# Attention, a gated recurrent scan over time, and a mixture-of-experts feed-forward

A Trainium2 kernel in raw Bass, and a series of changes to it. Each change is traced through the code, then its result is given.

The first part runs attention per batch and leaves the residual stream in `x2T`. The second part walks eight blocks of 64 time steps: TensorE computes three gate products into PSUM banks `RB`, `ZB` and `NB`, VectorE folds them and updates the state, and ScalarE supplies the sigmoids and the tanh. While block `blk` is scanned, the feed-forward of block `blk - 1` is threaded through the steps as 50 hidden chunks (`up`, `gate`, `products`, `high_half`, `low_half`, `down`), and a tail after the loops handles the last block. GpSimd copies states and, inside the block loop, forms the low halves of `hid`, while SP loads weights and gate inputs. Within each part, explicit semaphores order the engines against each other, several of them starting with a credit of one.

## The inputs

The reference program's inputs, by name, type and shape:

~~~text
x: float32 [4, 512, 512]
cond_2048: float32 [4, 512]
L0_attn_wq: float32 [512, 512]
L0_attn_wk: float32 [128, 512]
L0_attn_wv: float32 [128, 512]
L0_attn_wo: float32 [512, 512]
L0_cond2_W_ih: float32 [512, 1536]
L0_cond2_W_hh: float32 [512, 1536]
L0_cond2_b_ih: float32 [1536]
L0_cond2_b_hh: float32 [1536]
L0_ffn_gate_w: float32 [16, 512]
L0_ffn_w1: bfloat16 [16, 352, 512]
L0_ffn_w2: bfloat16 [16, 512, 352]
L0_ffn_w3: bfloat16 [16, 352, 512]
L0_ffn_sw1: bfloat16 [704, 512]
L0_ffn_sw2: bfloat16 [512, 704]
L0_ffn_sw3: bfloat16 [704, 512]
~~~

## The kernel

This version passes the check below. Parts that the changes do not touch are left out, as marked.

~~~python
from contextlib import ExitStack
import concourse.bass as bass
from concourse import mybir
P = 128
B, S, D = 4, 512, 512
NKV, G, HD = 8, 4, 16
E, TOPI, SI = 16, 352, 704
KT = D // P
ST = S // P
QT = NKV * G // 4
M3 = 3 * D // P
TB = 64
NBLK = S // TB
TOK = B * TB
ROWS = E * TOPI + SI
NCH = -(-ROWS // P)
PAIRS = TB // 2
SHARED, LOW = 32, 64
HALF = 2.0 ** 15
QS = 2.0 ** -4
CREDIT = 1
COLS, HALFC = 32, 16
ALU = mybir.AluOpType
ACT = mybir.ActivationFunctionType
AX = mybir.AxisListType
F32 = mybir.dt.float32
F16 = mybir.dt.float16
BF16 = mybir.dt.bfloat16
def build(nc, a):
    with ExitStack() as ctx:
        def keep(name, shape, dt):
            return ctx.enter_context(nc.sbuf_tensor(name, shape, dt))
        ps = ctx.enter_context(nc.psum_tensor("ps", [P, 8, 512], F32))
        x2T = keep("x2T", [P, KT, B, S], F32)
        whh = keep("whh", [P, 2, KT, 3 * D], F16)
        bias = keep("bias", [P, 2, M3], F32)
        gi_dram = nc.dram_tensor("gi_scratch", (NBLK, P, M3, B, TB), F32, kind="Internal").ap()
        nc.disable_value_cache = True
        attention(nc, a, ps, x2T, whh, bias, gi_dram)
        scan_and_ffn(nc, a, ps, x2T, whh, bias, gi_dram)
def attention(nc, a, ps, x2T, whh, bias, gi_dram):
    with ExitStack() as ctx:
        def sb(name, shape, dt):
            return ctx.enter_context(nc.sbuf_tensor(name, shape, dt))
        def sem(name):
            return ctx.enter_context(nc.semaphore(name))
# ... lines 47 to 94 left out
        JOBS = G0 + M3
        LOWS = KT + 2 + QT
        GROUPS = QT * ST * 2
# ... lines 98 to 100 left out
        def job_bank(n):
            return ps[:, 4 + n % 2, :]
        @block.sync
        def _(sp):
# ... lines 105 to 112 left out
            for n, (w, _s, size) in enumerate(pieces):
                sp.wait_ge(w_free, 2 + n)
                sp.dma_start(stage[:, 0:size], w).then_inc(w_in, 16)
            with sp.Fori(0, B) as b:
                sp.wait_ge(x2_done, b * KT + CREDIT)
                sp.dma_start(xT[:], a["xT"][bass.ds(b, 1)].rearrange("o (k p) s -> p (o k) s", p=P)).then_inc(x_in, 16)
# ... lines 119 to 125 left out
        @block.gpsimd
        def _(pool):
            nc.gpsimd.memset(ones[:], 1.0).then_inc(ones_set, 1)
            nc.gpsimd.memset(va[:], 1.0).then_inc(ready, 1)
            nc.gpsimd.memset(nmT[:], 0.0).then_inc(ready, 1)
            with pool.Fori(0, B) as b:
                pool.wait_ge(hat_done, b + 1)
                pool.wait_ge(job_done, b * JOBS + CREDIT)
                pool.sem_inc(passed, 1)
                nc.gpsimd.tensor_copy(pairW[:, 0], dist[:]).then_inc(hat_hi, 1)
                for t in range(QT):
                    pool.wait_ge(on_done, b * QT + t + 1 + CREDIT)
                    pool.sem_inc(passed, 1)
                    nc.gpsimd.tensor_copy(pairO[:, 0, t], on[:, t % 2]).then_inc(o_hi, 1)
                    pool.wait_ge(o_hi, b * QT + t + 1)
                    nc.gpsimd.tensor_tensor(pairO[:, 1, t], on[:, t % 2], pairO[:, 0, t], ALU.subtract).then_inc(o_lo, 1)
        @block.scalar
# ... lines 143 to 198 left out
        def _(dve):
# ... lines 200 to 209 left out
            for n, (w, sg, size) in enumerate(pieces):
                dve.wait_ge(w_sign, n + 1)
                nc.vector.tensor_reduce(sums[:, n:n + 1], stage[:, 0:size], AX.X, ALU.add,
                                        apply_absolute_value=True).then_inc(w_free, 1)
            dve.wait_ge(w_free, 6)
            nc.vector.tensor_copy(wsc[:], sums[:]).then_inc(summed, 1)
# ... lines 216 to 219 left out
            def link(ins):
                setup[0] += 1
                ins.then_inc(dve_step, 1)
                dve.wait_ge(dve_step, setup[0])
# ... lines 224 to 229 left out
            FIRST = setup[0]
            STEPS = 2 + 2 * QT
            with dve.Fori(0, B) as b:
                done = [0]
                def step(ins):
                    done[0] += 1
                    ins.then_inc(dve_step, 1)
                    dve.wait_ge(dve_step, b * STEPS + FIRST + done[0])
                dve.wait_ge(x_in, b * 32 + 32)
                step(nc.vector.tensor_scalar(grid[:], grid[:], 1.0, 0.5, ALU.add, ALU.mult))
                step(nc.vector.tensor_scalar(grid[:], grid[:], float(D - 1), 0.0, ALU.mult, ALU.max))
                nc.vector.tensor_scalar(grid[:], grid[:], float(D - 1), None, ALU.min).then_inc(grid_done, 1)
                dve.wait_ge(x_hi, b + 1)
                nc.vector.tensor_tensor(pairX[:, 1], xT[:], pairX[:, 0], ALU.subtract).then_inc(x_lo, 1)
# ... lines 244 to 266 left out
                dve.wait_ge(max_done, (b + 1) * GROUPS)
                nc.vector.tensor_scalar(nm[:], mx[:], -1.0, None, ALU.mult).then_inc(nm_done, 1)
                dve.wait_ge(nm_turned, b + 1)
                nc.vector.tensor_copy(nmT[0:32, :], ps[0:32, 6, 0:S // 2].bitcast(F16)).then_inc(nmT_done, 1)
                for t in range(QT):
# ... lines 272 to 276 left out
                    if t >= 2:
                        dve.wait_ge(o_lo, b * QT + t - 1)
                    nc.vector.tensor_tensor(on[:, t % 2], po, rec, ALU.mult).then_inc(on_done, 1)
                    dve.wait_ge(on_done, b * QT + t + 1 + CREDIT)
                for n in range(KT):
                    dve.wait_ge(job_done, b * JOBS + O0 + n + 1 + CREDIT)
                    nc.vector.scalar_tensor_tensor(out=x2T[:, n, bass.ds(b, 1), :].rearrange("p o s -> p (o s)"),
                                                   in0=job_bank(O0 + n), scalar=cs[:, 1:2], in1=xT[:, n],
                                                   op0=ALU.mult, op1=ALU.add).then_inc(x2_done, 1)
                for n in range(KT):
                    dve.wait_ge(x2_hi, b * KT + n + 1)
# ... lines 288 to 291 left out
        def _(pe):
            pe.sem_inc(job_done, CREDIT)
            pe.wait_ge(summed, 1)
            pe.wait_ge(ones_set, 1)
            pe.matmul(ps[:, 7, 0:4], ones[:], wsc[:], start=True, stop=True).then_inc(total, 1)
            pe.wait_ge(ready, 4)
            pe.wait_ge(const_in, 6 * 16)
            with pe.Fori(0, B) as b:
                def open_job(n):
# ... lines 301 to 311 left out
                    else:
                        pe.wait_ge(gi_done, b * M3 + last - G0 + 1 + CREDIT)
                def product(out, pairs, last_sem=None):
                    for i, (l, r) in enumerate(pairs):
                        mm = pe.matmul(out, l, r, start=(i == 0), stop=(i == len(pairs) - 1))
                    return mm
# ... lines 318 to 406 left out
def scan_and_ffn(nc, a, ps, x2T, whh, bias, gi_dram):
    with ExitStack() as ctx:
        def sb(name, shape, dt):
            return ctx.enter_context(nc.sbuf_tensor(name, shape, dt))
        def sem(name):
            return ctx.enter_context(nc.semaphore(name))
# ... lines 413 to 433 left out
        sg = sb("sg", [P, 2, TOK], F32)
        up1 = sb("up1", [P, TOK], F32)
        up2 = sb("up2", [P, TOK], F32)
        hidf = sb("hidf", [P, TOK], F32)
        hid = sb("hid", [P, 2, TOK], F16)
        xo = sb("xo", [P, KT, B, TB], F32)
# ... lines 440 to 442 left out
        identf = sb("identf", [P, P], F32)
        zero = sb("zero", [P, 512], F16)
        logit = sb("logit", [P, 2, E], F32)
        score = sb("score", [P, 2, E], F32)
# ... lines 447 to 461 left out
        wsb_done = sem("wsb_done")
        sg_done, gated, hidf_done, hid_hi, hid_lo, hid_zero = (
            sem("sg_done"), sem("gated"), sem("hidf_done"), sem("hid_hi"), sem("hid_lo"), sem("hid_zero"))
        hf_ready, logit_done, logit_ready, scored, rstep = (
            sem("hf_ready"), sem("logit_done"), sem("logit_ready"), sem("scored"), sem("rstep"))
# ... lines 467 to 469 left out
        RB, ZB, NB, WB, YB, LB = 0, 1, 2, 4, 5, 7
        UB = (3, LB)
        hi, lo = hcur[:, :, 0:B], hcur[:, :, HALFC:HALFC + B]
        def parts_of(tile):
            return tile.rearrange("p k (s c) -> p k c s", c=HALFC)[:, :, 0:B]
        DOWNS = NCH + 1
        NINIT = 5
        FIRST_UP = 1
        GATED0 = 3
        GI_HALF = TB // 2
        LEAD, LAST = 2, PAIRS - 1
        MID = PAIRS // 2 - 1
        CEND = LEAD + NCH // 2
        block = ctx.enter_context(nc.Block())
        @block.sync
        def _(sp):
# ... lines 486 to 490 left out
            def gi_half(blk, half):
                t = slice(half * GI_HALF, (half + 1) * GI_HALF)
                sp.dma_start(gi[:, :, :, t], gi_dram[bass.ds(blk, 1), :, :, :, t].rearrange("o p m b t -> p (o m) b t")).then_inc(gi_in[half], 16)
            def w13_load(f, k, u):
                sp.wait_ge(up_done, f * NCH + k + CREDIT)
                sp.dma_start(w13[:, u], a["w13"][bass.ds(k, 1)].rearrange("o p (w k i) -> p (o w) k i", w=2, k=KT)).then_inc(w13_in[u], 16)
            def w2_load(f, k, u):
                sp.wait_ge(down_done, f * DOWNS + k + CREDIT)
                sp.dma_start(w2[:, u], a["w2"][bass.ds(k, 1)].rearrange("o p d -> p (o d)")).then_inc(w2_in[u], 16)
            def chunks(f):
                w13_load(f, 0, 0)
                with sp.Fori(0, NCH // 2 - 1) as i:
                    w13_load(f, 2 * i + 1, 1)
                    w2_load(f, 2 * i, 0)
                    w13_load(f, 2 * i + 2, 0)
                    w2_load(f, 2 * i + 1, 1)
                w13_load(f, NCH - 1, 1)
                w2_load(f, NCH - 2, 0)
                w2_load(f, NCH - 1, 1)
            gi_half(0, 0)
            gi_half(0, 1)
            sp.wait_ge(h_ready, GI_HALF + 1)
            gi_half(1, 0)
            with sp.Fori(1, NBLK - 1) as blk:
                sp.wait_ge(h_ready, blk * TB + 1)
                gi_half(blk, 1)
                chunks(blk - 1)
                sp.wait_ge(h_ready, blk * TB + GI_HALF + 1)
                gi_half(blk + 1, 0)
            sp.wait_ge(h_ready, (NBLK - 1) * TB + 1)
            gi_half(NBLK - 1, 1)
            chunks(NBLK - 2)
            chunks(NBLK - 1)
            sp.wait_ge(out_done, 16 * NBLK + 16)
        @block.gpsimd
        def _(pool):
            pool.sem_inc(copied, CREDIT)
            pool.sem_inc(hid_lo, CREDIT)
            nc.gpsimd.memset(hcur[:], 0.0).then_inc(h_zero, 1)
            nc.gpsimd.memset(turn[:], 0.0).then_inc(h_zero, 1)
            nc.gpsimd.memset(dwT[:], 0.0).then_inc(dwT_zero, 1)
            nc.gpsimd.memset(w2[:], 0.0).then_inc(init, 1)
            nc.gpsimd.memset(zero[:], 0.0).then_inc(init, 1)
            pool.wait_ge(h_zero, 2)
            def gates(t, u):
                nc.gpsimd.tensor_copy(turn[:, u, :, :, 3 * HALFC:3 * HALFC + B].rearrange("p g k b -> p (g k) b"),
                                      gi[:, :, :, bass.ds(t, 1)].rearrange("p m b t -> p m (b t)")).then_inc(gates_set, 1)
            def copy_states(g, t):
                pool.wait_ge(h_ready, g + 2)
                pool.sem_inc(passed, 1)
                nc.gpsimd.tensor_copy(hb[:, :, :, :, bass.ds(t, 1)].rearrange("p s k b t -> p k s (b t)"),
                                      hcur[:].rearrange("p k (s c) -> p k s c", c=HALFC)[:, :, :, 0:B]).then_inc(copied, 1)
            def low_half(c):
                pool.wait_ge(hid_hi, c + 1)
                nc.gpsimd.tensor_tensor(hid[:, 1], hidf[:], hid[:, 0], ALU.subtract).then_inc(hid_lo, 1)
            def steps(blk, i0, i1, chunk):
                with pool.Fori(i0, i1) as i:
                    for u in range(2):
                        gates(2 * i + u + 1, 1 - u)
                        copy_states(blk * TB + 2 * i + u, 2 * i + u)
                        if chunk:
                            low_half((blk - 1) * NCH + 2 * (i - LEAD) + u)
            def first_gates(blk):
                pool.wait_ge(gi_in[0], blk * 16 + 16)
                pool.wait_ge(n_ready, blk * TB)
                pool.sem_inc(passed, 1)
                gates(0, 0)
            def second_half(blk):
                pool.wait_ge(gi_in[1], blk * 16 + 16)
                pool.sem_inc(passed, 1)
            def last_pair(blk):
                gates(TB - 1, 1)
                copy_states(blk * TB + TB - 2, TB - 2)
                copy_states(blk * TB + TB - 1, TB - 1)
            def clear_hidden(f):
                pool.wait_ge(hf_ready, f + 1)
                pool.wait_ge(down_done, f * DOWNS + CREDIT)
                pool.sem_inc(passed, 1)
                nc.gpsimd.memset(hid[:], 0.0).then_inc(hid_zero, 1)
            pool.wait_ge(gi_in[0], 16)
            gates(0, 0)
            steps(0, 0, MID, False)
            second_half(0)
            steps(0, MID, LAST, False)
            last_pair(0)
            with pool.Fori(1, NBLK) as blk:
                first_gates(blk)
                clear_hidden(blk - 1)
                steps(blk, 0, LEAD, False)
                steps(blk, LEAD, MID, True)
                second_half(blk)
                steps(blk, MID, CEND, True)
                steps(blk, CEND, LAST, False)
                last_pair(blk)
            clear_hidden(NBLK - 1)
        @block.scalar
        def _(act):
# ... lines 588 to 591 left out
            def gate(c, u):
                act.wait_ge(gated, 2 * c - 1 + GATED0)
                act.wait_ge(weighed, c + 1)
                nc.scalar.copy(wsb[:], ps[:, WB, 0:TOK]).then_inc(wsb_done, 1)
                act.wait_ge(up_done, c + 1 + FIRST_UP + CREDIT)
                nc.scalar.activation(sg[:, u], ps[:, UB[u], 0:TOK], ACT.Sigmoid).then_inc(sg_done, 1)
            def high_half(c, downs):
                act.wait_ge(down_done, downs + CREDIT)
                act.wait_ge(hidf_done, c + 1 + CREDIT)
                nc.scalar.copy(hid[:, 0], hidf[:]).then_inc(hid_hi, 1)
            def early(g, c=None, downs=None):
                act.wait_ge(ur_ready, g + 1)
                nc.scalar.activation(r[:], ur[:], ACT.Sigmoid).then_inc(r_ready, 1)
                if c is not None:
                    high_half(c, downs)
                act.wait_ge(uz_ready, g + 1)
                nc.scalar.activation(omz[:], uz[:], ACT.Sigmoid, scale=-1.0).then_inc(z_ready, 1)
                nc.scalar.activation(z[:], uz[:], ACT.Sigmoid).then_inc(z_ready, 1)
            def late(g):
                act.wait_ge(n_ready, g + 1)
                nc.scalar.activation(cand[:], npre[:], ACT.Tanh).then_inc(cand_ready, 1)
            def steps(blk, i0, i1, chunk):
                with act.Fori(i0, i1) as i:
                    for u in range(2):
                        g = blk * TB + 2 * i + u
                        k = 2 * (i - LEAD) + u
                        late(g)
                        if chunk:
                            gate((blk - 1) * NCH + k, u)
                            early(g + 1, (blk - 1) * NCH + k, (blk - 1) * DOWNS + k + 1)
                        else:
                            early(g + 1)
            def score_experts(f):
                act.wait_ge(logit_ready, f + 1)
                nc.scalar.activation(score[:], logit[:], ACT.Sigmoid).then_inc(scored, 1)
            def weights_high(f):
                act.wait_ge(turned, f + 1)
                nc.scalar.copy(dwT[0:E], ps[0:E, LB, 128:128 + TOK]).then_inc(dwT_hi, 1)
            def send(f):
                act.wait_ge(out_ready, f + 1 + CREDIT)
                act.dma_start(a["out"][bass.ds(f, 1)].rearrange("o p n -> p (o n)"),
                              xo[:].rearrange("p k b t -> p (k b t)")).then_inc(out_done, 16)
            early(0)
            steps(0, 0, LAST, False)
            late(TB - 2)
            early(TB - 1)
            late(TB - 1)
            with act.Fori(1, NBLK) as blk:
                g = blk * TB
                early(g)
                late(g)
                score_experts(blk - 1)
                early(g + 1)
                late(g + 1)
                early(g + 2)
                late(g + 2)
                weights_high(blk - 1)
                early(g + 3)
                late(g + 3)
                early(g + 4)
                steps(blk, LEAD, CEND, True)
                steps(blk, CEND, LAST, False)
                late(g + TB - 2)
                early(g + TB - 1)
                late(g + TB - 1)
                send(blk - 1)
            score_experts(NBLK - 1)
            weights_high(NBLK - 1)
            with act.Fori(0, NCH // 2) as i:
                for u in range(2):
                    gate((NBLK - 1) * NCH + 2 * i + u, u)
                    high_half((NBLK - 1) * NCH + 2 * i + u, (NBLK - 1) * DOWNS + 2 * i + u + 1)
            send(NBLK - 1)
        @block.vector
        def _(dve):
            dve.sem_inc(hidf_done, CREDIT)
            dve.sem_inc(gated, GATED0)
            dve.sem_inc(out_ready, CREDIT)
# ... lines 670 to 680 left out
            RSTEPS = 10
            def products(c, u):
                dve.wait_ge(hidf_done, c + CREDIT)
                dve.wait_ge(wsb_done, c + 1 + CREDIT)
                dve.wait_ge(sg_done, c + 1)
                nc.vector.tensor_tensor(up2[:], ps[:, UB[u], TOK:2 * TOK], wsb[:], ALU.mult).then_inc(gated, 1)
                nc.vector.tensor_tensor(up1[:], ps[:, UB[u], 0:TOK], sg[:, u], ALU.mult).then_inc(gated, 1)
            def early(g, u, c=None, cu=0):
                if c is not None:
                    products(c, cu)
                    dve.wait_ge(hid_lo, c + CREDIT)
                    dve.wait_ge(gated, c * 2 + 2 + GATED0)
                dve.wait_ge(r_done, g + 1)
                nc.vector.transpose(turn[:, u, 0, :, 0:COLS], ps[:, RB, 0:P].rearrange("p (k c) -> p k c", c=COLS)).then_inc(r_turned, 1)
                dve.wait_ge(r_turned, g + 1)
                dve.wait_ge(gates_set, g + 1)
                nc.vector.tensor_reduce(ur[:], parts_of(turn[:, u, 0]), AX.X, ALU.add).then_inc(ur_ready, 1)
                if c is not None:
                    nc.vector.tensor_tensor(hidf[:], up1[:], up2[:], ALU.mult).then_inc(hidf_done, 1)
                dve.wait_ge(z_done, g + 1)
                nc.vector.transpose(turn[:, u, 1, :, 0:COLS], ps[:, ZB, 0:P].rearrange("p (k c) -> p k c", c=COLS)).then_inc(z_turned, 1)
                dve.wait_ge(z_turned, g + 1)
                nc.vector.tensor_reduce(uz[:], parts_of(turn[:, u, 1]), AX.X, ALU.add).then_inc(uz_ready, 1)
            def late(g, u):
                dve.wait_ge(n_done, g + 1)
                nc.vector.transpose(turn_n[:, :, 0:COLS], ps[:, NB, 0:P].rearrange("p (k c) -> p k c", c=COLS)).then_inc(n_turned, 1)
                dve.wait_ge(n_turned, g + 1)
                dve.wait_ge(r_ready, g + 1)
                nc.vector.tensor_tensor(parts_of(turn[:, u, 2])[:, :, :, 0:3], parts_of(turn_n[:])[:, :, :, 0:3],
                                        r[:].unsqueeze(3).to_broadcast([P, KT, B, 3]), ALU.mult).then_inc(n_scaled, 1)
                dve.wait_ge(n_scaled, g + 1)
                nc.vector.tensor_reduce(npre[:], parts_of(turn[:, u, 2]), AX.X, ALU.add).then_inc(n_ready, 1)
                dve.wait_ge(copied, g + CREDIT)
                dve.wait_ge(z_ready, 2 * g + 2)
                nc.vector.tensor_tensor(zh[:], z[:], h[:], ALU.mult).then_inc(kept, 1)
                dve.wait_ge(kept, g + 1)
                dve.wait_ge(cand_ready, g + 1)
                nc.vector.tensor_tensor(fresh[:], cand[:], omz[:], ALU.mult).then_inc(fresh_done, 1)
                dve.wait_ge(fresh_done, g * 3 + 1)
                nc.vector.tensor_tensor(hi, fresh[:], zh[:], ALU.add).then_inc(fresh_done, 1)
                nc.vector.tensor_tensor(h[:], fresh[:], zh[:], ALU.add).then_inc(fresh_done, 1)
                dve.wait_ge(fresh_done, g * 3 + 3)
                nc.vector.tensor_tensor(lo, h[:], hi, ALU.subtract).then_inc(h_ready, 1)
            def gate_chunk(c, u):
                products(c, u)
                dve.wait_ge(hid_lo, c + CREDIT)
                dve.wait_ge(gated, c * 2 + 2 + GATED0)
                nc.vector.tensor_tensor(hidf[:], up1[:], up2[:], ALU.mult).then_inc(hidf_done, 1)
                dve.wait_ge(hid_hi, c + 1)
                nc.vector.tensor_tensor(hid[:, 1], hidf[:], hid[:, 0], ALU.subtract).then_inc(hid_lo, 1)
            def take_states(f):
                dve.wait_ge(copied, (f + 1) * TB + CREDIT)
                dve.wait_ge(up_done, f * NCH + FIRST_UP + CREDIT)
                nc.vector.tensor_copy(hf[:].rearrange("p s k t -> p (s k t)"), hb[:].rearrange("p s k b t -> p (s k b t)")).then_inc(hf_ready, 1)
            def take_logits(f):
                dve.wait_ge(logit_done, f + 1)
                nc.vector.tensor_reduce(logit[:], ps[:, LB, 0:4 * E].rearrange("p (t s e) -> p t e s", t=2, s=2), AX.X,
                                        ALU.add).then_inc(logit_ready, 1)
            def pick(f, n):
                done = [5 * n]
                def step(ins):
                    done[0] += 1
                    ins.then_inc(rstep, 1)
                    dve.wait_ge(rstep, f * RSTEPS + 3 + done[0])
                source = score if n == 0 else left
                step(nc.vector.tensor_reduce(best[:, n], source[:], AX.X, ALU.max))
                step(nc.vector.tensor_tensor(tie[:], source[:], best[:, n].unsqueeze(2).to_broadcast([P, 2, E]), ALU.is_equal))
                step(nc.vector.tensor_tensor(tie[:], tie[:], ne[:], ALU.mult))
                step(nc.vector.tensor_reduce(first[:], tie[:], AX.X, ALU.min))
                step(nc.vector.tensor_tensor(hit[:, n], tie[:], first[:].unsqueeze(2).to_broadcast([P, 2, E]), ALU.is_equal))
            def route_tokens(f):
                dve.wait_ge(scored, f + 1)
                pick(f, 0)
                nc.vector.scalar_tensor_tensor(out=left[:], in0=hit[:, 0], scalar=-4.0, in1=score[:],
                                               op0=ALU.mult, op1=ALU.add).then_inc(rtail, 1)
                dve.wait_ge(rtail, f * 5 + 1)
                pick(f, 1)
                nc.vector.tensor_tensor(hit[:, 0], hit[:, 0], hit[:, 1], ALU.add).then_inc(rtail, 1)
                nc.vector.tensor_tensor(best[:, 0], best[:, 0], best[:, 1], ALU.add).then_inc(rtail, 1)
                dve.wait_ge(rtail, f * 5 + 3)
                nc.vector.reciprocal(first[:], best[:, 0]).then_inc(rtail, 1)
                nc.vector.tensor_tensor(route[:], hit[:, 0], score[:], ALU.mult).then_inc(rtail, 1)
                dve.wait_ge(rtail, f * 5 + 5)
                nc.vector.tensor_tensor(left[:], route[:], first[:].unsqueeze(2).to_broadcast([P, 2, E]), ALU.mult).then_inc(routed, 1)
            def weights_low(f):
                dve.wait_ge(dwT_hi, f + 1)
                nc.vector.tensor_tensor(dwT[LOW:LOW + E], ps[0:E, LB, 128:128 + TOK], dwT[0:E], ALU.subtract).then_inc(dwT_lo, 1)
            def result(f):
                dve.wait_ge(down_done, (f + 1) * DOWNS + CREDIT)
                dve.wait_ge(out_done, f * 16 + 16)
                nc.vector.tensor_tensor(xo[:], ps[:, YB:YB + 2, :].rearrange("p y (k b t) -> p (y k) b t", k=2, b=B),
                                        x2T[:, :, :, bass.ds(f * TB, TB)], ALU.add).then_inc(out_ready, 1)
            def steps(blk, i0, i1, chunk):
                with dve.Fori(i0, i1) as i:
                    for u in range(2):
                        late(blk * TB + 2 * i + u, u)
                        early(blk * TB + 2 * i + u + 1, 1 - u,
                              (blk - 1) * NCH + 2 * (i - LEAD) + u if chunk else None, u)
            early(0, 0)
            steps(0, 0, LAST, False)
            late(TB - 2, 0)
            early(TB - 1, 1)
            late(TB - 1, 1)
            with dve.Fori(1, NBLK) as blk:
                g = blk * TB
                take_states(blk - 1)
                early(g, 0)
                late(g, 0)
                take_logits(blk - 1)
                early(g + 1, 1)
                late(g + 1, 1)
                route_tokens(blk - 1)
                early(g + 2, 0)
# ... lines 794 to 797 left out
                early(g + 4, 0)
                steps(blk, LEAD, CEND, True)
                steps(blk, CEND, LAST, False)
                late(g + TB - 2, 0)
                early(g + TB - 1, 1)
                result(blk - 1)
                late(g + TB - 1, 1)
            take_states(NBLK - 1)
            take_logits(NBLK - 1)
            route_tokens(NBLK - 1)
            weights_low(NBLK - 1)
            with dve.Fori(0, NCH // 2) as i:
                for u in range(2):
                    gate_chunk((NBLK - 1) * NCH + 2 * i + u, u)
            result(NBLK - 1)
        @block.tensor
        def _(pe):
            pe.wait_ge(init, NINIT)
            pe.wait_ge(init_in, 5 * 16)
            pe.sem_inc(up_done, CREDIT + FIRST_UP)
            pe.sem_inc(down_done, CREDIT)
            def scan_step(g):
                pe.wait_ge(h_ready, g + 1)
                for gate, (bank, done) in enumerate(((RB, r_done), (ZB, z_done), (NB, n_done))):
                    for k in range(KT):
                        for s in range(2):
                            for j in range(P // COLS):
                                at = gate * D + j * P
                                mm = pe.matmul(ps[j * COLS:(j + 1) * COLS, bank, 0:P], hcur[:, k], whh[:, s, k, at:at + P],
                                               start=(k + s == 0), stop=(k == KT - 1 and s == 1), skip_group_check=True)
                    mm.then_inc(done, 1)
            def up_opens(c, u, loads):
                pe.wait_ge(w13_in[u], loads * 16)
                pe.wait_ge(gated, 2 * c - 2 + GATED0)
                pe.wait_ge(wsb_done, c + CREDIT)
            def up(k, u):
                for w in range(2):
                    for kk in range(KT):
                        for s in range(2):
                            mm = pe.matmul(ps[:, UB[u], w * TOK:(w + 1) * TOK], w13[:, u, w, kk], hf[:, s, kk],
                                           start=(w + kk + s == 0), stop=(kk == KT - 1 and s == 1), skip_group_check=True)
                    if w == 0:
                        pe.matmul(ps[:, WB, 0:TOK], owner[:, bass.ds(k, 1)].rearrange("p o i -> p (o i)"), dwT[:],
                                  start=True, stop=True).then_inc(weighed, 1)
                mm.then_inc(up_done, 1)
            def down(c, slot, loads):
                pe.wait_ge(w2_in[slot], loads * 16 + 16)
                pe.wait_ge(hid_lo, c + CREDIT)
                for d in range(KT):
                    for s in range(2):
                        mm = pe.matmul(ps[:, YB + d // 2, (d % 2) * TOK:(d % 2 + 1) * TOK], w2[:, slot, d * P:(d + 1) * P],
                                       hid[:, s], start=False, stop=False, skip_group_check=True)
                mm.then_inc(down_done, 1)
            def logits(f):
                pe.wait_ge(hf_ready, f + 1)
                for t in range(2):
                    for k in range(KT):
                        for s in range(2):
                            mm = pe.matmul(ps[:, LB, t * 2 * E:(t + 1) * 2 * E], hf[:, s, k, t * P:(t + 1) * P],
                                           gw[:, k].rearrange("p s e -> p (s e)"), start=(t + k + s == 0),
                                           stop=(k == KT - 1 and s == 1), skip_group_check=True)
                mm.then_inc(logit_done, 1)
                pe.wait_ge(out_ready, f + CREDIT)
                for y in range(2):
                    pe.matmul(ps[:, YB + y, :], zero[:, 0:P], zero[:], start=True, stop=False, skip_group_check=True)
            def turn_weights(f):
                pe.wait_ge(routed, f + 1)
                for t in range(2):
                    mm = pe.transpose(ps[0:E, LB, (t + 1) * P:(t + 2) * P], left[:, t], identf[:])
                mm.then_inc(turned, 1)
            def start_chunks(f):
                pe.wait_ge(dwT_hi, f + 1)
                pe.wait_ge(dwT_lo, f + 1)
                pe.wait_ge(hid_zero, f + 1)
                pe.sem_inc(passed, 1)
            def steps(blk, i0, i1, chunk):
                with pe.Fori(i0, i1) as i:
                    for u in range(2):
                        c = (blk - 1) * NCH + 2 * (i - LEAD) + u
                        loads = (blk - 1) * (NCH // 2) + i - LEAD
                        if chunk:
                            up_opens(c, u, loads + 1)
                        scan_step(blk * TB + 2 * i + u)
                        if chunk:
                            up(2 * (i - LEAD) + u, u)
                            down(c, 1 - u, loads + u)
            steps(0, 0, PAIRS, False)
            with pe.Fori(1, NBLK) as blk:
                g = blk * TB
                scan_step(g)
                logits(blk - 1)
                scan_step(g + 1)
                scan_step(g + 2)
                turn_weights(blk - 1)
                scan_step(g + 3)
                start_chunks(blk - 1)
                steps(blk, LEAD, CEND, True)
                scan_step(g + 2 * CEND)
                down(blk * NCH, 1, blk * (NCH // 2))
                scan_step(g + 2 * CEND + 1)
                steps(blk, CEND + 1, PAIRS, False)
            f = NBLK - 1
            logits(f)
            turn_weights(f)
            start_chunks(f)
            with pe.Fori(0, NCH // 2) as i:
                for u in range(2):
                    loads = f * (NCH // 2) + i
                    up_opens(f * NCH + 2 * i + u, u, loads + 1)
                    up(2 * i + u, u)
                    down(f * NCH + 2 * i + u, 1 - u, loads + u)
            down(NBLK * NCH, 1, NBLK * (NCH // 2))
def kernel(x, cond_2048, L0_attn_wq, L0_attn_wk, L0_attn_wv, L0_attn_wo, L0_cond2_W_ih, L0_cond2_W_hh,
           L0_cond2_b_ih, L0_cond2_b_hh, L0_ffn_gate_w, L0_ffn_w1, L0_ffn_w2, L0_ffn_w3, L0_ffn_sw1,
           L0_ffn_sw2, L0_ffn_sw3):
    import numpy as np
    import concourse.bacc as bacc
    from concourse.bass_utils import run_bass_kernel_spmd
    unit = np.arange(D).reshape(P // COLS, KT, COLS).transpose(1, 0, 2).reshape(D)
    def rows(w):
        return w.reshape(-1, P, w.shape[-1]).transpose(1, 0, 2)
# ... lines 919 to 925 left out
    def hidden(w, sw):
        flat = np.concatenate([np.asarray(w).reshape(E * TOPI, D), np.asarray(sw)])
        return np.concatenate([flat, np.zeros((NCH * P - ROWS, D), flat.dtype)])
# ... lines 929 to 937 left out
    owner[SHARED, E * TOPI:ROWS] = 1
    sel = np.repeat(np.eye(P, 32, dtype=np.float16)[:, :, None], P, axis=2)
    cst = np.zeros((P, 8), np.float32)
    cst[:, 0:KT] = -(r[:, None] + P * np.arange(KT))
    cst[:, 4] = np.where(r % 32 >= HD, -QS, 0.0)
    arrays = {
# ... lines 944 to 953 left out
        "identf": np.eye(P, dtype=np.float32), "sel": sel, "cst": cst,
        "mask": np.stack([np.where(r[None, :] > r[:, None], HALF, 0.0), np.where(r[None, :] < r[:, None], HALF, 0.0)],
                         axis=1).astype(np.float16),
        "ne": np.broadcast_to(np.arange(E, dtype=np.float32) - 100, (P, 2, E)),
# ... lines 958 to 960 left out
    for name, value in arrays.items():
        arrays[name] = value = np.ascontiguousarray(value)
        a[name] = nc.dram_tensor("in_" + name, value.shape, mybir.dt.from_np(value.dtype), kind="ExternalInput").ap()
    a["out"] = nc.dram_tensor("out", (NBLK, P, KT * B * TB), F32, kind="ExternalOutput").ap()
    build(nc, a)
    got = run_bass_kernel_spmd(nc, [{"in_" + n: v for n, v in arrays.items()}], core_ids=[0]).results[0]["out"]
    return np.ascontiguousarray(got.reshape(NBLK, P, KT, B, TB).transpose(3, 0, 4, 2, 1).reshape(B, S, D))
~~~

## The check

Each version is built for the chip and then run in the instruction-level simulator with its race detector on. The run must end, and the outputs must be finite and agree with the reference within bounds. A version can fail by a data race (a PSUM bank conflict among them), a semaphore race, a deadlock, NaN or inf, wrong values, a read of memory that it has not written, or a refusal by the build. The simulator fills memory that was never written with NaN and refuses most reads of bytes that still belong to an earlier tile.

## Change 1, to the kernel above

~~~diff
--- before.py
+++ after.py
@@ -20,6 +20,7 @@
 QS = 2.0 ** -4
 CREDIT = 1
 COLS, HALFC = 32, 16
+WARM = 8
 ALU = mybir.AluOpType
 ACT = mybir.ActivationFunctionType
 AX = mybir.AxisListType
@@ -600,10 +601,10 @@
                 act.wait_ge(hidf_done, c + 1 + CREDIT)
                 nc.scalar.copy(hid[:, 0], hidf[:]).then_inc(hid_hi, 1)
             def early(g, c=None, downs=None):
+                if c is not None:
+                    high_half(c, downs)
                 act.wait_ge(ur_ready, g + 1)
                 nc.scalar.activation(r[:], ur[:], ACT.Sigmoid).then_inc(r_ready, 1)
-                if c is not None:
-                    high_half(c, downs)
                 act.wait_ge(uz_ready, g + 1)
                 nc.scalar.activation(omz[:], uz[:], ACT.Sigmoid, scale=-1.0).then_inc(z_ready, 1)
                 nc.scalar.activation(z[:], uz[:], ACT.Sigmoid).then_inc(z_ready, 1)
@@ -690,13 +691,12 @@
                     products(c, cu)
                     dve.wait_ge(hid_lo, c + CREDIT)
                     dve.wait_ge(gated, c * 2 + 2 + GATED0)
+                    nc.vector.tensor_tensor(hidf[:], up1[:], up2[:], ALU.mult).then_inc(hidf_done, 1)
                 dve.wait_ge(r_done, g + 1)
                 nc.vector.transpose(turn[:, u, 0, :, 0:COLS], ps[:, RB, 0:P].rearrange("p (k c) -> p k c", c=COLS)).then_inc(r_turned, 1)
                 dve.wait_ge(r_turned, g + 1)
                 dve.wait_ge(gates_set, g + 1)
                 nc.vector.tensor_reduce(ur[:], parts_of(turn[:, u, 0]), AX.X, ALU.add).then_inc(ur_ready, 1)
-                if c is not None:
-                    nc.vector.tensor_tensor(hidf[:], up1[:], up2[:], ALU.mult).then_inc(hidf_done, 1)
                 dve.wait_ge(z_done, g + 1)
                 nc.vector.transpose(turn[:, u, 1, :, 0:COLS], ps[:, ZB, 0:P].rearrange("p (k c) -> p k c", c=COLS)).then_inc(z_turned, 1)
                 dve.wait_ge(z_turned, g + 1)
@@ -826,6 +826,9 @@
                                 mm = pe.matmul(ps[j * COLS:(j + 1) * COLS, bank, 0:P], hcur[:, k], whh[:, s, k, at:at + P],
                                                start=(k + s == 0), stop=(k == KT - 1 and s == 1), skip_group_check=True)
                     mm.then_inc(done, 1)
+            def warm():
+                for _ in range(WARM):
+                    pe.matmul(ps[:, WB, :], zero[:, 0:P], zero[:], start=True, stop=True, skip_group_check=True)
             def up_opens(c, u, loads):
                 pe.wait_ge(w13_in[u], loads * 16)
                 pe.wait_ge(gated, 2 * c - 2 + GATED0)
@@ -881,20 +884,25 @@
                         if chunk:
                             up(2 * (i - LEAD) + u, u)
                             down(c, 1 - u, loads + u)
+                        else:
+                            warm()
             steps(0, 0, PAIRS, False)
             with pe.Fori(1, NBLK) as blk:
                 g = blk * TB
                 scan_step(g)
                 logits(blk - 1)
                 scan_step(g + 1)
+                warm()
                 scan_step(g + 2)
                 turn_weights(blk - 1)
                 scan_step(g + 3)
+                warm()
                 start_chunks(blk - 1)
                 steps(blk, LEAD, CEND, True)
                 scan_step(g + 2 * CEND)
                 down(blk * NCH, 1, blk * (NCH // 2))
                 scan_step(g + 2 * CEND + 1)
+                warm()
                 steps(blk, CEND + 1, PAIRS, False)
             f = NBLK - 1
             logits(f)
~~~

The change moves the `hidf` multiply in VectorE's `early` ahead of the `r_done` wait, calls `high_half` first in ScalarE's `early`, and adds `warm()`, zero matmuls into bank `WB`, at several points in the TensorE stream. Two things are to be checked: whether every `warm()` write to `ps[:, WB, :]` is ordered after ScalarE's last read into `wsb`, and whether `high_half`'s waits are satisfiable before `ur_ready` is awaited.

Chunk c's only read of bank `WB` is `nc.scalar.copy(wsb[:], ps[:, WB, 0:TOK])` in `gate`. `products` waits `wsb_done, c + 1 + CREDIT`, the `hidf` multiply follows, `high_half` waits for that multiply, `low_half` waits for `hid_hi`, and its subtract raises `hid_lo`. TensorE's `down(blk * NCH, 1, blk * (NCH // 2))` waits for `hid_lo` at 50 * blk + 1, which is the credit plus every chunk so far. Each `warm()` stands after that `down` or ahead of a block's first `up`; block 0 has no chunk, and chunk steps hold no `warm()`. So every `warm()` write follows the last copy.

`high_half` needs k + 1 `down`s of its block and `hidf_done` at c + 2. The matching `down` waits on chunk c - 1's `hid_lo`. The multiply, now ahead of `r_done`, needs `wsb_done` and `sg_done` from `gate`, which ScalarE issues before `early`, and chunk c - 1's `hid_lo`, which also closes the old reads of `hidf`. VectorE's preceding `late(g)` uses step g's `r_ready` and `z_ready`. Nothing there needs the sigmoid queued behind `high_half`, so both waits are met and `ur_ready` follows.

Verdict: it passes the check.

Result: the version passed the check.

## Change 2, on top of change 1

~~~diff
--- before.py
+++ after.py
@@ -500,7 +500,7 @@
                 sp.dma_start(w2[:, u], a["w2"][bass.ds(k, 1)].rearrange("o p d -> p (o d)")).then_inc(w2_in[u], 16)
             def chunks(f):
                 w13_load(f, 0, 0)
-                with sp.Fori(0, NCH // 2 - 1) as i:
+                for i in range(0, NCH // 2 - 1):
                     w13_load(f, 2 * i + 1, 1)
                     w2_load(f, 2 * i, 0)
                     w13_load(f, 2 * i + 2, 0)
@@ -512,7 +512,7 @@
             gi_half(0, 1)
             sp.wait_ge(h_ready, GI_HALF + 1)
             gi_half(1, 0)
-            with sp.Fori(1, NBLK - 1) as blk:
+            for blk in range(1, NBLK - 1):
                 sp.wait_ge(h_ready, blk * TB + 1)
                 gi_half(blk, 1)
                 chunks(blk - 1)
@@ -545,7 +545,7 @@
                 pool.wait_ge(hid_hi, c + 1)
                 nc.gpsimd.tensor_tensor(hid[:, 1], hidf[:], hid[:, 0], ALU.subtract).then_inc(hid_lo, 1)
             def steps(blk, i0, i1, chunk):
-                with pool.Fori(i0, i1) as i:
+                for i in range(i0, i1):
                     for u in range(2):
                         gates(2 * i + u + 1, 1 - u)
                         copy_states(blk * TB + 2 * i + u, 2 * i + u)
@@ -601,10 +601,10 @@
                 act.wait_ge(hidf_done, c + 1 + CREDIT)
                 nc.scalar.copy(hid[:, 0], hidf[:]).then_inc(hid_hi, 1)
             def early(g, c=None, downs=None):
+                act.wait_ge(ur_ready, g + 1)
+                nc.scalar.activation(r[:], ur[:], ACT.Sigmoid).then_inc(r_ready, 1)
                 if c is not None:
                     high_half(c, downs)
-                act.wait_ge(ur_ready, g + 1)
-                nc.scalar.activation(r[:], ur[:], ACT.Sigmoid).then_inc(r_ready, 1)
                 act.wait_ge(uz_ready, g + 1)
                 nc.scalar.activation(omz[:], uz[:], ACT.Sigmoid, scale=-1.0).then_inc(z_ready, 1)
                 nc.scalar.activation(z[:], uz[:], ACT.Sigmoid).then_inc(z_ready, 1)
@@ -637,7 +637,7 @@
             late(TB - 2)
             early(TB - 1)
             late(TB - 1)
-            with act.Fori(1, NBLK) as blk:
+            for blk in range(1, NBLK):
                 g = blk * TB
                 early(g)
                 late(g)
@@ -658,7 +658,7 @@
                 send(blk - 1)
             score_experts(NBLK - 1)
             weights_high(NBLK - 1)
-            with act.Fori(0, NCH // 2) as i:
+            for i in range(0, NCH // 2):
                 for u in range(2):
                     gate((NBLK - 1) * NCH + 2 * i + u, u)
                     high_half((NBLK - 1) * NCH + 2 * i + u, (NBLK - 1) * DOWNS + 2 * i + u + 1)
@@ -771,7 +771,7 @@
                 nc.vector.tensor_tensor(xo[:], ps[:, YB:YB + 2, :].rearrange("p y (k b t) -> p (y k) b t", k=2, b=B),
                                         x2T[:, :, :, bass.ds(f * TB, TB)], ALU.add).then_inc(out_ready, 1)
             def steps(blk, i0, i1, chunk):
-                with dve.Fori(i0, i1) as i:
+                for i in range(i0, i1):
                     for u in range(2):
                         late(blk * TB + 2 * i + u, u)
                         early(blk * TB + 2 * i + u + 1, 1 - u,
@@ -781,7 +781,7 @@
             late(TB - 2, 0)
             early(TB - 1, 1)
             late(TB - 1, 1)
-            with dve.Fori(1, NBLK) as blk:
+            for blk in range(1, NBLK):
                 g = blk * TB
                 take_states(blk - 1)
                 early(g, 0)
@@ -806,7 +806,7 @@
             take_logits(NBLK - 1)
             route_tokens(NBLK - 1)
             weights_low(NBLK - 1)
-            with dve.Fori(0, NCH // 2) as i:
+            for i in range(0, NCH // 2):
                 for u in range(2):
                     gate_chunk((NBLK - 1) * NCH + 2 * i + u, u)
             result(NBLK - 1)
@@ -874,7 +874,7 @@
                 pe.wait_ge(hid_zero, f + 1)
                 pe.sem_inc(passed, 1)
             def steps(blk, i0, i1, chunk):
-                with pe.Fori(i0, i1) as i:
+                for i in range(i0, i1):
                     for u in range(2):
                         c = (blk - 1) * NCH + 2 * (i - LEAD) + u
                         loads = (blk - 1) * (NCH // 2) + i - LEAD
@@ -887,7 +887,7 @@
                         else:
                             warm()
             steps(0, 0, PAIRS, False)
-            with pe.Fori(1, NBLK) as blk:
+            for blk in range(1, NBLK):
                 g = blk * TB
                 scan_step(g)
                 logits(blk - 1)
@@ -896,13 +896,11 @@
                 scan_step(g + 2)
                 turn_weights(blk - 1)
                 scan_step(g + 3)
-                warm()
                 start_chunks(blk - 1)
                 steps(blk, LEAD, CEND, True)
                 scan_step(g + 2 * CEND)
                 down(blk * NCH, 1, blk * (NCH // 2))
                 scan_step(g + 2 * CEND + 1)
-                warm()
                 steps(blk, CEND + 1, PAIRS, False)
             f = NBLK - 1
             logits(f)
~~~

The change turns many hardware loops of the scan phase into Python loops, puts ScalarE's `high_half` back after the sigmoid into `r`, and drops two of the `warm()` calls. Two things are to be checked: whether the unrolled bodies yield the same slices and wait thresholds beside the loops that remain `Fori`, and whether `high_half` in its new place keeps `hidf_done`, `hid_hi` and `r_ready` free of a circular wait.

`range(i0, i1)` and `Fori(i0, i1)` visit the same values, and each slice and threshold is an expression in `blk`, `i` and `u`. VectorE and TensorE walk `steps(blk, LEAD, CEND, True)` over 2 to 26, which is 25 pairs or 50 chunks; ScalarE's remaining `act.Fori(i0, i1)` has the same bounds. GpSimd, inside its remaining `pool.Fori(1, NBLK)`, splits at `MID` into 13 + 12 pairs. SP's 24 trips load `w13` chunks 1 to 48 and `w2` chunks 0 to 47, with the others outside. Chunk c therefore carries one number on all engines.

In a chunk step ScalarE runs `gate`, then waits `ur_ready`, writes `r`, then calls `high_half`. VectorE reaches `ur_ready` through `products`, fed by `gate`; `hid_lo` at c + 1, which is chunk c - 1's; the multiply raising `hidf_done` to c + 2; and `r_done` of `scan_step(g + 1)`. TensorE gets there past `down(c, …)`, also on `hid_lo` at c + 1. None of this needs chunk c's `hid_hi`. `r_ready` is raised ahead of `high_half`, whose `hidf_done` is already there, so no circle exists. Dropping two `warm()` calls only removes writes.

Verdict: it passes the check.

Result: the version passed the check.

## Change 3, on top of change 2

~~~diff
--- before.py
+++ after.py
@@ -574,7 +574,7 @@
             second_half(0)
             steps(0, MID, LAST, False)
             last_pair(0)
-            with pool.Fori(1, NBLK) as blk:
+            for blk in range(1, NBLK):
                 first_gates(blk)
                 clear_hidden(blk - 1)
                 steps(blk, 0, LEAD, False)
@@ -601,10 +601,10 @@
                 act.wait_ge(hidf_done, c + 1 + CREDIT)
                 nc.scalar.copy(hid[:, 0], hidf[:]).then_inc(hid_hi, 1)
             def early(g, c=None, downs=None):
+                if c is not None:
+                    high_half(c, downs)
                 act.wait_ge(ur_ready, g + 1)
                 nc.scalar.activation(r[:], ur[:], ACT.Sigmoid).then_inc(r_ready, 1)
-                if c is not None:
-                    high_half(c, downs)
                 act.wait_ge(uz_ready, g + 1)
                 nc.scalar.activation(omz[:], uz[:], ACT.Sigmoid, scale=-1.0).then_inc(z_ready, 1)
                 nc.scalar.activation(z[:], uz[:], ACT.Sigmoid).then_inc(z_ready, 1)
@@ -612,7 +612,7 @@
                 act.wait_ge(n_ready, g + 1)
                 nc.scalar.activation(cand[:], npre[:], ACT.Tanh).then_inc(cand_ready, 1)
             def steps(blk, i0, i1, chunk):
-                with act.Fori(i0, i1) as i:
+                for i in range(i0, i1):
                     for u in range(2):
                         g = blk * TB + 2 * i + u
                         k = 2 * (i - LEAD) + u
@@ -896,17 +896,19 @@
                 scan_step(g + 2)
                 turn_weights(blk - 1)
                 scan_step(g + 3)
+                warm()
                 start_chunks(blk - 1)
                 steps(blk, LEAD, CEND, True)
                 scan_step(g + 2 * CEND)
                 down(blk * NCH, 1, blk * (NCH // 2))
                 scan_step(g + 2 * CEND + 1)
+                warm()
                 steps(blk, CEND + 1, PAIRS, False)
             f = NBLK - 1
             logits(f)
             turn_weights(f)
             start_chunks(f)
-            with pe.Fori(0, NCH // 2) as i:
+            for i in range(0, NCH // 2):
                 for u in range(2):
                     loads = f * (NCH // 2) + i
                     up_opens(f * NCH + 2 * i + u, u, loads + 1)
~~~

The change unrolls further loops on GpSimd, ScalarE and TensorE, calls `high_half` first in ScalarE's `early`, and adds `warm()` before `start_chunks` and after the last chunk's `down`. Two things are to be checked: whether each added `warm()` write to bank `WB` is ordered after ScalarE's copy into `wsb`, and whether `high_half` can obtain `down_done` and `hidf_done` without needing the `r_ready` that now follows it.

One added `warm()` sits between `scan_step(g + 3)` and `start_chunks(blk - 1)`, the other after `down(blk * NCH, 1, blk * (NCH // 2))` and a scan step. For `blk` = 1 the first precedes every `up`, so no copy into `wsb` has been released. The `down` of block 1 waits for `hid_lo` at 51: the credit plus 50 `low_half`s. Each `low_half` waited for `hid_hi`, each `high_half` for `hidf_done`, and each multiply for `products`, which waited `wsb_done, c + 1 + CREDIT`. That closes chunk 49's copy before the second `warm()` and before the next block's first one.

Take the first chunk, at step 68. ScalarE runs `gate(0, 0)`, then `early(69, 0, 1)`, so `high_half` wants `down_done` 2 and `hidf_done` 2. The first `down` waits `hid_lo` 1, GpSimd's credit. The multiply stands before `r_done` in VectorE's `early` and needs `wsb_done` and `sg_done` from `gate`, plus the same `hid_lo`. For later chunks `hid_lo` at c + 1 comes from the previous chunk's `low_half`, released by its `high_half`. VectorE wants step 69's `r_ready` only in `late(69)`, after the multiply, so `high_half` never waits on what follows it.

Verdict: it passes the check.

Result: the version passed the check.

## Change 4, on top of change 1

~~~diff
--- before.py
+++ after.py
@@ -20,7 +20,7 @@
 QS = 2.0 ** -4
 CREDIT = 1
 COLS, HALFC = 32, 16
-WARM = 8
+WARM = 10
 ALU = mybir.AluOpType
 ACT = mybir.ActivationFunctionType
 AX = mybir.AxisListType
@@ -828,7 +828,7 @@
                     mm.then_inc(done, 1)
             def warm():
                 for _ in range(WARM):
-                    pe.matmul(ps[:, WB, :], zero[:, 0:P], zero[:], start=True, stop=True, skip_group_check=True)
+                    pe.matmul(ps[:, RB, P:512], zero[:, 0:P], zero[:, 0:3 * P], start=True, stop=True, skip_group_check=True)
             def up_opens(c, u, loads):
                 pe.wait_ge(w13_in[u], loads * 16)
                 pe.wait_ge(gated, 2 * c - 2 + GATED0)
~~~

The change raises `WARM` from 8 to 10 and moves the `warm()` matmuls from bank `WB` to columns `P:512` of bank `RB`. Two things are to be checked: whether `warm()` cannot write bank `RB` while VectorE's transpose reads `ps[:, RB, 0:P]`, and whether its `start=True` clears no written-bits that an open accumulation of `scan_step` in `RB` depends on.

`scan_step(0)` fills `ps[..., RB, 0:P]`, raises `r_done`, then fills `ZB` and `NB`; `steps(0, 0, PAIRS, False)` calls `warm()` next. VectorE's `early(0, 0)` waits `r_done` at 1 and transposes `ps[:, RB, 0:P]`, raising `r_turned`. TensorE never waits on `r_turned`. Its next wait on VectorE is `h_ready` at 2 in `scan_step(1)`, which stands after `warm()`. Ten matmuls into `ps[:, RB, P:512]` are therefore free to run while the transpose reads the same bank. Both span all four partition quadrants.

Separate columns give no protection. The Trainium skill, "PSUM — Partial Sum Buffer", says two engines in one bank and quadrant at once collide whether or not their bytes overlap, and the colliding read returns wrong data. The first `warm()` is unordered against the first transpose: a bank race, real on a chip.

As for `start=True`, each quadrant's `RB` group of eight matmuls is complete when `warm()` begins, and the next `scan_step` opens every quadrant with `start=(k + s == 0)`. Cleared bits hurt no open sum, and 384 columns fit within `zero`.

Verdict: it fails with a data race.

Result: the version failed with a data race.

~~~text
PsumBankConflict: PSUM bank conflict (core 0): PE WRITE(ps) and the earlier DVE READ(ps) both use PSUM bank 0, partitions 0-31, and nothing orders them: the earlier instruction is DVE instruction #491 and engine PE is only synchronized with DVE instructions through #490. Two engines may not access one 2048-byte PSUM bank within the same 32-partition quadrant at the same time, reads included and whether or not their bytes overlap (here partitions 0-127 on DVE and 0-127 on PE): the bank is one single-ported RAM per partition and the hardware does not arbitrate. On trn2 the NEFF runs to completion and NRT reports TRAINIUM_NC_ERROR_TYPE_PSUM_COLLISION (NRT_EXEC_COMPLETED_WITH_ERR, code 1004), a colliding read can return corrupted data and a colliding Activation or DVE write is mostly dropped; measured for every pairing of a PE write, an Activation read or write and a DVE read or write in one block, clean across quadrants and across banks. Order the two with a semaphore wait, or put them on different banks. (neuron-cc's scheduler fences such pairs, in a pass concourse does not run; Tile serializes the accesses to each PSUM bank.)
[cut]
~~~

## Change 5, on top of change 2

~~~diff
--- before.py
+++ after.py
@@ -574,7 +574,7 @@
             second_half(0)
             steps(0, MID, LAST, False)
             last_pair(0)
-            with pool.Fori(1, NBLK) as blk:
+            for blk in range(1, NBLK):
                 first_gates(blk)
                 clear_hidden(blk - 1)
                 steps(blk, 0, LEAD, False)
@@ -601,10 +601,10 @@
                 act.wait_ge(hidf_done, c + 1 + CREDIT)
                 nc.scalar.copy(hid[:, 0], hidf[:]).then_inc(hid_hi, 1)
             def early(g, c=None, downs=None):
+                if c is not None:
+                    high_half(c, downs)
                 act.wait_ge(ur_ready, g + 1)
                 nc.scalar.activation(r[:], ur[:], ACT.Sigmoid).then_inc(r_ready, 1)
-                if c is not None:
-                    high_half(c, downs)
                 act.wait_ge(uz_ready, g + 1)
                 nc.scalar.activation(omz[:], uz[:], ACT.Sigmoid, scale=-1.0).then_inc(z_ready, 1)
                 nc.scalar.activation(z[:], uz[:], ACT.Sigmoid).then_inc(z_ready, 1)
@@ -612,7 +612,7 @@
                 act.wait_ge(n_ready, g + 1)
                 nc.scalar.activation(cand[:], npre[:], ACT.Tanh).then_inc(cand_ready, 1)
             def steps(blk, i0, i1, chunk):
-                with act.Fori(i0, i1) as i:
+                for i in range(i0, i1):
                     for u in range(2):
                         g = blk * TB + 2 * i + u
                         k = 2 * (i - LEAD) + u
@@ -884,29 +884,28 @@
                         if chunk:
                             up(2 * (i - LEAD) + u, u)
                             down(c, 1 - u, loads + u)
-                        else:
-                            warm()
             steps(0, 0, PAIRS, False)
-            for blk in range(1, NBLK):
+            with pe.Fori(1, NBLK) as blk:
                 g = blk * TB
                 scan_step(g)
                 logits(blk - 1)
                 scan_step(g + 1)
-                warm()
                 scan_step(g + 2)
                 turn_weights(blk - 1)
                 scan_step(g + 3)
+                warm()
                 start_chunks(blk - 1)
                 steps(blk, LEAD, CEND, True)
                 scan_step(g + 2 * CEND)
                 down(blk * NCH, 1, blk * (NCH // 2))
                 scan_step(g + 2 * CEND + 1)
+                warm()
                 steps(blk, CEND + 1, PAIRS, False)
             f = NBLK - 1
             logits(f)
             turn_weights(f)
             start_chunks(f)
-            with pe.Fori(0, NCH // 2) as i:
+            for i in range(0, NCH // 2):
                 for u in range(2):
                     loads = f * (NCH // 2) + i
                     up_opens(f * NCH + 2 * i + u, u, loads + 1)
~~~

The change unrolls more GpSimd, ScalarE and TensorE loops, returns TensorE's block loop to `Fori`, calls `high_half` first in ScalarE's `early`, and redistributes the `warm()` calls. Two things are to be checked: whether TensorE's register-valued `blk` gives correct thresholds and slices in the unrolled `steps`, and whether the `warm()` after `scan_step(g + 2 * CEND + 1)` is ordered after ScalarE's last read of bank `WB`.

TensorE's `blk` is a register again, while `i` in `steps` is a Python integer, from 2 to 26 in the chunk steps. The slices use `2 * (i - LEAD) + u`, `u` and `slot`, none of which holds `blk`, so `owner` is indexed by the constants 0 to 49. Only thresholds mix the two, among them those from `c = (blk - 1) * NCH + 2 * (i - LEAD) + u` and `loads = (blk - 1) * (NCH // 2) + i - LEAD`. At `blk` = 1 the first chunk gives c = 0 and a `w13_in` threshold of 16; at `blk` = 7 the last gives c = 349 and `loads` = 174. The constants would give the same.

The later `warm()` stands after `down(blk * NCH, 1, blk * (NCH // 2))`, which waits `hid_lo` at 50 * blk + 1. That subtract followed `hid_hi`, then `hidf_done`, then `products`, which waited `wsb_done` of the chunk. ScalarE's last `WB` read is closed there, also for the next block's `warm()` before `start_chunks`.

`high_half`, now first in `early`, needs a `down` gated by chunk c - 1 and a multiply placed ahead of `r_done`; neither needs `r_ready` of that step.

Verdict: it passes the check.

Result: the version passed the check.
